# A change to a kernel

A Trainium2 kernel in Tile for eight cores. Each change is traced through the code before it is run; then its result is given, and at the end why.

## The inputs

From the reference program:

~~~python
kernel_name = 'mk_prb_d1_jaxref_r8_21286a'
~~~

The reference program's inputs, by name, type and shape, before any split over the cores:

~~~text
L0_attn_x: bfloat16 [4, 1024, 128]
L0_attn_Wqkv: bfloat16 [128, 384]
L0_attn_Wproj: bfloat16 [128, 128]
L0_ffn_Wg: bfloat16 [128, 512]
L0_ffn_bg: bfloat16 [512]
L0_ffn_Wu: bfloat16 [128, 512]
L0_ffn_bu: bfloat16 [512]
L0_ffn_Wd: bfloat16 [512, 128]
L0_ffn_bd: bfloat16 [128]
L0_ffn_Wq: bfloat16 [128, 512]
L0_ffn_keys: bfloat16 [4, 64, 2, 64]
L0_ffn_down_embed: bfloat16 [512, 128]
L0_ffn_up_embed: bfloat16 [512, 128]
~~~

## The kernel

This version passes the check below.

~~~python
import numpy as np
import ml_dtypes
import concourse.bass as bass
import concourse.tile as tile
from concourse import mybir
BF = mybir.dt.bfloat16
F32 = mybir.dt.float32
I32 = mybir.dt.int32
ALU = mybir.AluOpType
ACTF = mybir.ActivationFunctionType
AX = mybir.AxisListType
ET = mybir.EngineType
NH, DH, C = 16, 8, 128
T = 1024
NKT = 8
SCALE = 1.0 / float(np.sqrt(8.0))
LIMIT = 75.0 * float(np.sqrt(8.0))
def input_shard_spec():
    return {"L0_attn_x": (("core_a", "core_b"), None, None)}
def _tables():
    bf = ml_dtypes.bfloat16
    hm = (np.arange(128)[:, None] // DH == np.arange(NH)[None, :]).astype(np.float32)
    hm8 = (np.arange(128)[:, None] % 64 // DH == np.arange(8)[None, :]).astype(np.float32)
    con = np.concatenate([np.eye(128, dtype=np.float32), hm, hm8], axis=1)
    inv = 1.0 / 10000.0 ** (np.arange(0, DH, 2, dtype=np.float32) / DH)
    fr = np.arange(T, dtype=np.float32)[None, :] * inv[:, None]
    cos = np.tile(np.repeat(np.cos(fr), 2, axis=0), (NH, 1))
    sin = np.tile(np.repeat(np.sin(fr), 2, axis=0), (NH, 1))
    rope = np.stack([cos, sin], axis=1)
    par = np.repeat(np.array([[0.0], [1.0]], np.float32), NH, axis=1)
    return con.astype(bf), rope.astype(bf), par.astype(bf)
def kernel(tc: tile.TileContext, ins: dict, outs: list) -> None:
    nc = tc.nc
    out = outs[0]
    con_np, rope_np, par_np = _tables()
    con_d = nc.inline_tensor(con_np, name="c_con")
    rope_d = nc.inline_tensor(rope_np, name="c_rope")
    par_d = nc.inline_tensor(par_np, name="c_par")
    eng = {ET.PE, ET.Activation, ET.DVE, ET.Pool, ET.SP}
    with (
        tc.sbuf_pool(name="const", bufs=1) as cp,
        tc.sbuf_pool(name="work", bufs=2) as wp,
        tc.sbuf_pool(name="pp", bufs=8) as ppool,
        tc.psum_pool(name="sc", bufs=2) as scp,
        tc.psum_pool(name="ya", bufs=2) as yap,
        tc.psum_pool(name="ms", bufs=2) as msp,
        tc.manual_schedule(engines=eng),
    ):
        x_sb = cp.tile([128, NKT, C], BF, name="x_sb")
        xv = ins["L0_attn_x"][0].rearrange("(p kt) c -> p kt c", kt=NKT)
        nc.sync.dma_start(out=x_sb[:, 0:4, :], in_=xv[:, 0:4, :])
        nc.scalar.dma_start(out=x_sb[:, 4:8, :], in_=xv[:, 4:8, :])
        con = cp.tile([128, 136 + NH], BF, name="con")
        nc.sync.dma_start(out=con[:], in_=con_d[:])
        ident = con[:, 0:128]
        hm = con[:, 128 : 128 + NH]
        hm8 = con[:, 128 + NH : 136 + NH]
        wqkv = cp.tile([128, 384], BF, name="wqkv")
        nc.sync.dma_start(out=wqkv[:], in_=ins["L0_attn_Wqkv"][:, :])
        down = cp.tile([128, 4, 128], BF, name="down")
        nc.sync.dma_start(out=down[:], in_=ins["L0_ffn_down_embed"].rearrange("(p a) d -> p a d", a=4))
        wq = cp.tile([128, 512], BF, name="wq")
        nc.sync.dma_start(out=wq[:], in_=ins["L0_ffn_Wq"][:, :])
        rope = cp.tile([128, 2, T], BF, name="rope")
        nc.sync.dma_start(out=rope[:], in_=rope_d[:])
        keys = cp.tile([128, 2, 128], BF, name="keys")
        nc.sync.dma_start(out=keys[:], in_=ins["L0_ffn_keys"].rearrange("h k p n -> (h k) (p n)").rearrange("(a r) f -> r a f", a=2))
        wg = cp.tile([128, 512], BF, name="wg")
        nc.sync.dma_start(out=wg[:], in_=ins["L0_ffn_Wg"][:, :])
        bgu = cp.tile([128, 8], BF, name="bgu")
        nc.sync.dma_start(out=bgu[:, 0:4], in_=ins["L0_ffn_bg"].rearrange("(p a) -> p a", a=4))
        nc.sync.dma_start(out=bgu[:, 4:8], in_=ins["L0_ffn_bu"].rearrange("(p a) -> p a", a=4))
        wu = cp.tile([128, 512], BF, name="wu")
        nc.sync.dma_start(out=wu[:], in_=ins["L0_ffn_Wu"][:, :])
        wd = cp.tile([128, 4, 128], BF, name="wd")
        nc.sync.dma_start(out=wd[:], in_=ins["L0_ffn_Wd"].rearrange("(p a) d -> p a d", a=4))
        up = cp.tile([128, 4, 128], BF, name="up")
        nc.sync.dma_start(out=up[:], in_=ins["L0_ffn_up_embed"].rearrange("(p a) d -> p a d", a=4))
        par_sp = nc.sync.partition_id() % 2
        par_act = nc.scalar.partition_id() % 2
        par_dve = nc.vector.partition_id() % 2
        parow = cp.tile([1, NH], BF, name="parow")
        nc.sync.dma_start(out=parow[:], in_=par_d[bass.ds(par_sp, 1)])
        xo = cp.tile([128, 4, C], BF, name="xo")
        xov = ins["L0_attn_x"][0].rearrange("(g p two) c -> two p g c", two=2, p=128)
        nc.sync.dma_start(out=xo[:], in_=xov[bass.ds(par_sp, 1)].rearrange("o p g c -> (o p) g c"))
        wproj = cp.tile([128, 128], BF, name="wproj")
        nc.sync.dma_start(out=wproj[:], in_=ins["L0_attn_Wproj"][:, :])
        bd = cp.tile([128, 128], BF, name="bd")
        nc.sync.dma_start(out=bd[:], in_=ins["L0_ffn_bd"][:].unsqueeze(0).to_broadcast([128, 128]))
        wz = cp.tile([128, 512], BF, name="wz")
        nc.gpsimd.memset(wz[:], 0.0)
        eps = cp.tile([128, 1], F32, name="eps")
        nc.gpsimd.memset(eps[:], 1e-5)
        xnT = cp.tile([128, T + 8], BF, name="xnT")
        nc.gpsimd.memset(xnT[:, 0:1], 0.0)
        vaug = cp.tile([128, NKT, NH, 9], BF, name="vaug")
        nc.gpsimd.memset(vaug[:, :, :, 8:9], 1.0)
        pz = [cp.tile([128, NH, 128], BF, name=f"pz{i}") for i in range(2)]
        wrot = cp.tile([128, 256], BF, name="wrot")
        hmx = cp.tile([128, 8, 128], BF, name="hmx")
        dact = cp.tile([128, 1], F32, name="dact")
        nc.scalar.activation(out=dact[:], in_=eps[:], func=ACTF.Sqrt)
        dummy = scp.tile([128, 512], F32, name="dummy", tag="sc")
        def heat(n):
            for _ in range(n):
                nc.tensor.matmul(dummy[:], lhsT=wz[:, 0:128], rhs=wz[:], start=True, stop=True)
        st = cp.tile([128, NKT, 6], F32, name="st")
        mv = cp.tile([128, NKT, 2], F32, name="mv")
        sd = cp.tile([128, NKT], F32, name="sd")
        rstd = cp.tile([128, NKT], F32, name="rstd")
        nmr = cp.tile([128, NKT], F32, name="nmr")
        xn = cp.tile([128, NKT, C], BF, name="xn")
        downT = cp.tile([128, 4, 128], BF, name="downT")
        wqT = cp.tile([128, 4, 128], BF, name="wqT")
        keysT = cp.tile([128, 256], BF, name="keysT")
        wqs = cp.tile([128, 4, 128], BF, name="wqs")
        wqk = cp.tile([128, 512], BF, name="wqk")
        bcol = cp.tile([128, 8], F32, name="bcol")
        def bst(kt):
            nc.vector.bn_stats(out=st[:, kt, :], in_=x_sb[:, kt, :])
        def bag(kt):
            nc.vector.bn_aggr(out=mv[:, kt, :], in_=st[:, kt, :])
        def sq(hf):
            ks = slice(hf * 4, hf * 4 + 4)
            nc.scalar.activation(out=sd[:, ks], in_=mv[:, ks, 1], func=ACTF.Sqrt, bias=eps[:])
        def rcp(hf):
            ks = slice(hf * 4, hf * 4 + 4)
            nc.vector.reciprocal(out=rstd[:, ks], in_=sd[:, ks])
        def norm(kt, e):
            e.tensor_scalar(out=xn[:, kt, :], in0=x_sb[:, kt, :], scalar1=mv[:, kt, 0:1], scalar2=rstd[:, kt : kt + 1], op0=ALU.subtract, op1=ALU.mult)
        def norm_act(kt):
            nc.scalar.activation(out=xn[:, kt, :], in_=x_sb[:, kt, :], func=ACTF.Identity, scale=rstd[:, kt : kt + 1], bias=nmr[:, kt : kt + 1])
        heat(6)
        wv2 = wqkv[:, 0:256].rearrange("p (i two) -> p i two", two=2)
        wr2 = wrot[:].rearrange("p (i two) -> p i two", two=2)
        nc.gpsimd.tensor_scalar(out=wr2[:, :, 0], in0=wv2[:, :, 1], scalar1=-1.0, scalar2=None, op0=ALU.mult)
        nc.gpsimd.tensor_copy(out=wr2[:, :, 1], in_=wv2[:, :, 0])
        for kt in range(4):
            bst(kt)
        for kt in range(4):
            bag(kt)
        sq(0)
        bst(4)
        bst(5)
        rcp(0)
        bst(6)
        nc.vector.scalar_tensor_tensor(out=nmr[:, 0:1], in0=mv[:, 0, 0:1], scalar=-1.0, in1=rstd[:, 0:1], op0=ALU.mult, op1=ALU.mult)
        bst(7)
        for kt in range(4, 8):
            bag(kt)
        norm(3, nc.gpsimd)
        pd = msp.tile([128, 4, 128], BF, name="pd", tag="ms")
        for c in range(4):
            nc.tensor.transpose(out=pd[:, c, :], in_=down[:, c, :], identity=ident)
        nc.scalar.copy(out=downT[:], in_=pd[:])
        norm_act(0)
        sq(1)
        nc.scalar.activation(out=dact[:], in_=eps[:], func=ACTF.Silu)
        norm(1, nc.vector)
        norm(2, nc.vector)
        rcp(1)
        norm(7, nc.gpsimd)
        norm(4, nc.vector)
        norm(5, nc.vector)
        norm(6, nc.vector)
        nc.gpsimd.tensor_copy(out=wqs[:].rearrange("d h (p n) -> d p h n", p=2), in_=wq[:].rearrange("d (p h n) -> d p h n", p=2, h=4))
        heat(3)
        pts = [yap.tile([128, 4, 128], BF, name="pt", tag="ya") for _ in range(2)]
        for kt in (0, 1, 2, 3):
            nc.tensor.transpose(out=pts[0][:, kt, :], in_=xn[:, kt, :], identity=ident)
        heat(1)
        for kt in (4, 5, 6, 7):
            nc.tensor.transpose(out=pts[1][:, kt % 4, :], in_=xn[:, kt, :], identity=ident)
        pk = msp.tile([128, 2, 128], BF, name="pk", tag="ms")
        for a in range(2):
            nc.tensor.transpose(out=pk[:, a, :], in_=keys[:, a, :], identity=ident)
        pw = scp.tile([128, 4, 128], BF, name="pw", tag="sc")
        for h in range(4):
            nc.tensor.transpose(out=pw[:, h, :], in_=wqs[:, h, :], identity=ident)
        heat(3)
        for hf, pr_ in enumerate((par_dve, par_act)):
            ov_ = xnT[:, bass.ds(hf * 4 + 1 - pr_, 1024)].rearrange("c (p k) -> c k p", k=8)[:, 0:4, :]
            if hf == 0:
                nc.vector.tensor_copy(out=ov_, in_=pts[0][:])
            else:
                nc.scalar.copy(out=ov_, in_=pts[1][:])
        nc.vector.tensor_copy(out=wqT[:], in_=pw[:])
        nc.scalar.copy(out=keysT[:], in_=pk[:].rearrange("p a b -> p (a b)"))
        xoT = xnT[:, 0:T].rearrange("c (i two) -> c i two", two=2)[:, :, 1]
        nc.gpsimd.tensor_copy(out=bcol[:], in_=bgu[:])
        nc.gpsimd.tensor_copy(out=hmx[:], in_=hm8.unsqueeze(2).to_broadcast([128, 8, 128]))
        nc.gpsimd.tensor_copy(out=vaug[0:1, 0, :, 8], in_=parow[:])
        for z_ in pz:
            nc.gpsimd.memset(z_[:, :, 0:64], 0.0)
        act = cp.tile([128, 4, 512], BF, name="act")
        se = cp.tile([128, 4, 512], BF, name="se")
        rq = rope[:].rearrange("c s (i two) -> c s i two", two=2)
        q1 = wp.tile([128, 512], BF, name="q1")
        q2 = wp.tile([128, 512], BF, name="q2")
        qr = cp.tile([128, 512], BF, name="qr")
        k1 = wp.tile([128, 1024], BF, name="k1")
        k2 = wp.tile([128, 1024], BF, name="k2")
        kT = cp.tile([128, T], BF, name="kT")
        qz = cp.tile([128, 8, 512], BF, name="qz")
        wg4 = wg[:].rearrange("d (m a) -> d a m", a=4)
        wu4 = wu[:].rearrange("d (m a) -> d a m", a=4)
        sgs = {}
        pus = {}
        def do_ht(c):
            ph = msp.tile([128, 512], F32, name="ph", tag="ms")
            nc.tensor.matmul(ph[:], lhsT=downT[:, c, :], rhs=xoT, start=True, stop=True)
            nc.scalar.activation(out=se[:, c, :], in_=ph[:], func=ACTF.Silu)
        def do_g(c):
            pg = msp.tile([128, 512], F32, name="pg", tag="ms")
            nc.tensor.matmul(pg[:], lhsT=wg4[:, c, :], rhs=xoT, start=True, stop=True)
            sg = cp.tile([128, 512], BF, name=f"sg{c}")
            nc.scalar.activation(out=sg[:], in_=pg[:], func=ACTF.Silu, bias=bcol[:, c : c + 1])
            sgs[c] = sg
        def u_mm(c):
            pus[c] = msp.tile([128, 512], F32, name="pu", tag="ms")
            nc.tensor.matmul(pus[c][:], lhsT=wu4[:, c, :], rhs=xoT, start=True, stop=True)
        def u_ev(c):
            nc.vector.scalar_tensor_tensor(out=act[:, c, :], in0=pus[c][:], scalar=bcol[:, 4 + c : 5 + c], in1=sgs[c][:], op0=ALU.add, op1=ALU.mult)
        def do_qz(g, e):
            s = slice(g * 128, g * 128 + 128)
            e.tensor_tensor(out=qz[:, :, s], in0=qr[:, s].unsqueeze(1).to_broadcast([128, 8, 128]), in1=hmx[:], op=ALU.mult)
        def k_mm(hf, ka, kb):
            s = slice(hf * 512, hf * 512 + 512)
            nc.tensor.matmul(ka, lhsT=wqkv[:, 128:256], rhs=xnT[:, s], start=True, stop=True)
            nc.tensor.matmul(kb, lhsT=wrot[:, 128:256], rhs=xnT[:, s], start=True, stop=True)
        def k_rope(hf, ka, kb):
            s = slice(hf * 512, hf * 512 + 512)
            nc.vector.tensor_tensor(out=k1[:, s], in0=ka, in1=rope[:, 0, s], op=ALU.mult)
            nc.vector.tensor_tensor(out=k2[:, s], in0=kb, in1=rope[:, 1, s], op=ALU.mult)
            nc.vector.tensor_tensor(out=kT[:, s], in0=k1[:, s], in1=k2[:, s], op=ALU.add)
        def v_mm(hf, pv):
            for j in range(4):
                kt = hf * 4 + j
                nc.tensor.matmul(pv[:, j, :, :].rearrange("p h d -> p (h d)"), lhsT=xnT[:, kt * 128 : kt * 128 + 128], rhs=wqkv[:, 256:384], start=True, stop=True)
        def v_ev(hf, pv):
            nc.vector.tensor_copy(out=vaug[:, hf * 4 : hf * 4 + 4, :, 0:8], in_=pv[:])
        xb = cp.tile([128, 4, C], F32, name="xb")
        def do_xb():
            nc.gpsimd.tensor_tensor(out=xb[:], in0=xo[:], in1=bd[:].unsqueeze(1).to_broadcast([128, 4, 128]), op=ALU.add)
        ffn = cp.tile([128, 4, C], F32, name="ffn")
        S = [dict() for _ in range(4)]
        def xo_g(g):
            return xnT[:, g * 256 : g * 256 + 256].rearrange("c (i two) -> c i two", two=2)[:, :, 1]
        def e0(g):
            d = S[g]
            sim = msp.tile([128, 8, 64], F32, name="sim", tag="ms")
            nc.tensor.matmul(sim[:].rearrange("p a b -> p (a b)"), lhsT=xo_g(g), rhs=wqk[:], start=True, stop=True)
            d["sim"] = sim
        def e0v(g):
            d = S[g]
            sim = d["sim"]
            mx = cp.tile([128, 8, 8], F32, name=f"mx{g}")
            for i in range(8):
                nc.vector.max(out=mx[:, i, :], in_=sim[:, i, :])
            cen = cp.tile([128, 352], F32, name=f"cen{g}")
            mxb = mx[:, :, 0:1]
            nc.vector.tensor_tensor(out=cen[:, 0:256].rearrange("p (h k) -> p h k", h=4), in0=sim[:, 4:8, :], in1=mxb[:, 4:8].to_broadcast([128, 4, 64]), op=ALU.subtract)
            nc.vector.tensor_tensor(out=cen[:, 256:288].rearrange("p (h k) -> p h k", h=4), in0=sim[:, 0:4, 0:8], in1=mxb[:, 0:4].to_broadcast([128, 4, 8]), op=ALU.subtract)
            nc.vector.tensor_tensor(out=cen[:, 288:352].rearrange("p (h k) -> p h k", h=8), in0=mx[:], in1=mxb.to_broadcast([128, 8, 8]), op=ALU.subtract)
            d["cen"] = cen
        def e1(g):
            d = S[g]
            ex = cp.tile([128, 352], F32, name=f"ex{g}")
            nc.scalar.activation(out=ex[:], in_=d["cen"][:], func=ACTF.Exp)
            d["ey"] = ex[:, 0:256].rearrange("p (h k) -> p h k", h=4)
            d["e8"] = ex[:, 256:288].rearrange("p (h k) -> p h k", h=4)
            d["et"] = ex[:, 288:352].rearrange("p (h k) -> p h k", h=8)
        def e2a(g):
            d = S[g]
            pr = cp.tile([128, 4, 8, 8], F32, name=f"pr{g}")
            nc.gpsimd.tensor_tensor(out=pr[:], in0=d["et"][:, 0:4, :].unsqueeze(3).to_broadcast([128, 4, 8, 8]), in1=d["et"][:, 4:8, :].unsqueeze(2).to_broadcast([128, 4, 8, 8]), op=ALU.mult)
            d["pr"] = pr
        def e2b(g):
            d = S[g]
            p8 = cp.tile([128, 4, 8], F32, name=f"p8{g}")
            for h in range(4):
                nc.vector.max(out=p8[:, h, :], in_=d["pr"][:, h, :, :].rearrange("p a b -> p (a b)"))
            d["p8"] = p8
        def e2c(g):
            d = S[g]
            z = cp.tile([128, 4], F32, name=f"z{g}")
            nc.vector.tensor_reduce(out=z[:], in_=d["p8"][:], axis=AX.X, op=ALU.add)
            d["z"] = z
        def e2d(g):
            d = S[g]
            rz = cp.tile([128, 4], F32, name=f"rz{g}")
            nc.vector.reciprocal(out=rz[:], in_=d["z"][:])
            d["rz"] = rz
        def e2e(g):
            d = S[g]
            exn = cp.tile([128, 4, 8], F32, name=f"exn{g}")
            nc.gpsimd.tensor_tensor(out=exn[:], in0=d["e8"], in1=d["rz"][:].unsqueeze(2).to_broadcast([128, 4, 8]), op=ALU.mult)
            d["exn"] = exn
            d["E"] = cp.tile([128, 4, 8, 64], F32, name=f"E{g}")
            d["W"] = cp.tile([128, 4, 512], BF, name=f"W{g}")
            d["ws"] = cp.tile([128, 4], F32, name=f"ws{g}")
        def e2t(g):
            d = S[g]
            thr = cp.tile([128, 4], F32, name=f"thr{g}")
            nc.vector.scalar_tensor_tensor(out=thr[:], in0=d["p8"][:, :, 7], scalar=1.0 - 2.0**-20, in1=d["rz"][:], op0=ALU.mult, op1=ALU.mult)
            d["thr"] = thr
        def e3(g, h):
            d = S[g]
            nc.gpsimd.tensor_tensor(out=d["E"][:, h], in0=d["ey"][:, h, :].unsqueeze(1).to_broadcast([128, 8, 64]), in1=d["exn"][:, h, :].unsqueeze(2).to_broadcast([128, 8, 64]), op=ALU.mult)
        def e4(g, h):
            d = S[g]
            e2_ = d["E"][:, h].rearrange("p a b -> p (a b)")
            nc.vector.scalar_tensor_tensor(out=d["W"][:, h, :], in0=e2_, scalar=d["thr"][:, h : h + 1], in1=e2_, op0=ALU.is_ge, op1=ALU.mult, accum_out=d["ws"][:, h : h + 1])
        def e4r(g):
            d = S[g]
            wt = cp.tile([128, 4], F32, name=f"wt{g}")
            nc.gpsimd.tensor_scalar(out=wt[:], in0=d["ws"][:], scalar1=-1.0, scalar2=1.0, op0=ALU.mult, op1=ALU.add)
            nc.gpsimd.tensor_tensor(out=d["W"][:, :, 511], in0=d["W"][:, :, 511], in1=wt[:], op=ALU.add)
        def e5(g):
            d = S[g]
            W4 = d["W"][:].rearrange("p h (m a) -> p h a m", a=4)
            gT = [msp.tile([128, 4, 64], F32, name="gT", tag="ms") for _ in range(2)]
            for c in range(4):
                for h in range(4):
                    for r in range(2):
                        rs_ = slice(r * 64, r * 64 + 64)
                        nc.tensor.matmul(gT[r][:, c, :], lhsT=W4[rs_, h, c, :], rhs=con[rs_, r * 64 : r * 64 + 64], start=(h == 0), stop=(h == 3))
            d["gT"] = gT
        def e5a(g):
            d = S[g]
            A = cp.tile([128, 4, 128], BF, name=f"A{g}")
            for r in range(2):
                o = g * 128 + r * 64
                nc.vector.tensor_tensor(out=A[:, :, r * 64 : r * 64 + 64], in0=d["gT"][r][:], in1=se[:, :, o : o + 64], op=ALU.mult)
            d["A"] = A
        def e6(g):
            d = S[g]
            tsl = slice(g * 128, g * 128 + 128)
            po = msp.tile([128, 128], F32, name="po", tag="ms")
            for c in range(4):
                nc.tensor.matmul(po[:], lhsT=act[:, c, tsl], rhs=wd[:, c, :], start=(c == 0), stop=False)
            for c in range(4):
                nc.tensor.matmul(po[:], lhsT=d["A"][:, c, :], rhs=up[:, c, :], start=False, stop=(c == 3))
            d["po"] = po
        def e6a(g):
            nc.vector.tensor_tensor(out=ffn[:, g, :], in0=S[g]["po"][:], in1=xb[:, g, :], op=ALU.add)
        ysl = cp.tile([128, 4, NH, DH], BF, name="ysl")
        flag = cp.tile([128, 1], I32, name="flag")
        G = {}
        def gd_pool():
            nc.gpsimd.memset(ysl[:], 0.0)
        def gd0():
            mqk = cp.tile([128, 2], F32, name="mqk")
            nc.vector.tensor_reduce(out=mqk[:, 0:1], in_=qr[:], axis=AX.X, op=ALU.max, apply_absolute_value=True)
            G["mqk"] = mqk
        def gd1():
            nc.vector.tensor_reduce(out=G["mqk"][:, 1:2], in_=kT[:], axis=AX.X, op=ALU.max, apply_absolute_value=True)
        def gd2a():
            bnd = cp.tile([128, 128], BF, name="bnd")
            nc.vector.tensor_tensor(out=bnd[:], in0=G["mqk"][:, 0:1].to_broadcast([128, 128]), in1=G["mqk"][:, 1:2].to_broadcast([128, 128]), op=ALU.mult)
            G["bnd"] = bnd
        def gd2b():
            G["pbn"] = msp.tile([128, NH], F32, name="pbn", tag="ms")
            nc.tensor.matmul(G["pbn"][:], lhsT=G["bnd"][:], rhs=hm, start=True, stop=True)
        def gd2c():
            bmx = cp.tile([128, 1], F32, name="bmx")
            nc.vector.tensor_reduce(out=bmx[:], in_=G["pbn"][:], axis=AX.X, op=ALU.max)
            nc.vector.tensor_scalar(out=flag[:], in0=bmx[:], scalar1=LIMIT, scalar2=None, op0=ALU.is_gt)
        def gd_if():
            rv = nc.values_load(flag[0:1, 0:1], engines=[ET.PE, ET.Activation, ET.DVE, ET.Pool, ET.SP], min_val=0, max_val=1)
            with tc.If(rv > 0):
                cm = cp.tile([128, 256], BF, name="cm")
                nc.gpsimd.memset(cm[:], 0.0)
                nc.gpsimd.affine_select(out=cm[:], in_=cm[:], pattern=[[-1, 256]], compare_op=ALU.is_ge, fill=-1e30, base=1, channel_multiplier=2)
                pad = cp.tile([1, NH], BF, name="pad")
                nc.gpsimd.tensor_scalar(out=pad[:], in0=parow[:], scalar1=1e30, scalar2=-1e30, op0=ALU.mult, op1=ALU.add)
                on1 = cp.tile([1, 128], BF, name="on1")
                nc.gpsimd.memset(on1[:], 1.0)
                with tc.For_i(0, NH, 1) as h:
                    qh = wp.tile([128, 4, 128], BF, name="qh")
                    nc.vector.tensor_tensor(out=qh[:], in0=qr[:].rearrange("c (g q) -> c g q", g=4), in1=con[:, bass.ds(h + 128, 1)].unsqueeze(2).to_broadcast([128, 4, 128]), op=ALU.mult)
                    for g in range(4):
                        n = 256 * (g + 1)
                        halves = [(a, min(512, n - a)) for a in range(0, n, 512)]
                        rm = wp.tile([128, 2], F32, name="rm")
                        sls = []
                        for i, (a, w) in enumerate(halves):
                            sl = msp.tile([128, 512], F32, name="sl", tag="ms")
                            last = a + w == n
                            nc.tensor.matmul(sl[:, 0:w], lhsT=qh[:, g, :], rhs=kT[:, a : a + w], start=True, stop=False, skip_group_check=True)
                            if last:
                                nc.tensor.matmul(sl[:, w - 256 : w], lhsT=ident, rhs=cm[:], start=False, stop=(a > 0), skip_group_check=True)
                            if a == 0:
                                nc.tensor.matmul(sl[:, 0:1], lhsT=on1[:], rhs=pad[:, 0:1], start=False, stop=True, skip_group_check=True)
                            nc.vector.tensor_reduce(out=rm[:, i : i + 1], in_=sl[:, 0:w], axis=AX.X, op=ALU.max)
                            sls.append(sl)
                        nm = wp.tile([128, 1], F32, name="nm")
                        nc.vector.tensor_reduce(out=nm[:], in_=rm[:, 0 : len(halves)], axis=AX.X, op=ALU.max)
                        nc.vector.tensor_scalar(out=nm[:], in0=nm[:], scalar1=-SCALE, scalar2=None, op0=ALU.mult)
                        pe = wp.tile([128, 1024], BF, name="pe")
                        for sl, (a, w) in zip(sls, halves):
                            nc.scalar.activation(out=pe[:, a : a + w], in_=sl[:, 0:w], func=ACTF.Exp, scale=SCALE, bias=nm[:])
                        pT = msp.tile([128, 8, 128], BF, name="pT", tag="ms")
                        for kt in range(2 * g + 2):
                            nc.tensor.transpose(out=pT[:, kt, :], in_=pe[:, kt * 128 : kt * 128 + 128], identity=ident)
                        pS = wp.tile([128, 8, 128], BF, name="pS")
                        nc.scalar.copy(out=pS[:, 0 : 2 * g + 2, :], in_=pT[:, 0 : 2 * g + 2, :])
                        py = msp.tile([128, 9], F32, name="py", tag="ms")
                        for kt in range(2 * g + 2):
                            nc.tensor.matmul(py[:], lhsT=pS[:, kt, :], rhs=vaug[:, kt, bass.ds(h, 1), :].rearrange("p o e -> p (o e)"), start=(kt == 0), stop=(kt == 2 * g + 1))
                        ry = wp.tile([128, 1], F32, name="ry")
                        nc.vector.reciprocal(out=ry[:], in_=py[:, 8:9])
                        nc.vector.tensor_scalar(out=ysl[:, g, bass.ds(h, 1), :].rearrange("p o e -> p (o e)"), in0=py[:, 0:8], scalar1=ry[:], scalar2=None, op0=ALU.mult)
        chunks = []
        for g in range(4):
            for kt in [2 * g, 2 * g + 1] + list(range(2 * g)):
                if kt == 2 * g + 1:
                    chunks.append((g, kt, 0, 16, 64))
                else:
                    chunks.append((g, kt, 0, 8, 0))
                    chunks.append((g, kt, 8, 16, 0))
        NCH = len(chunks)
        first_of = {}
        last_of = {}
        for n, ch in enumerate(chunks):
            first_of.setdefault(ch[0], n)
            last_of[ch[0]] = n
        scs, Ps, yas = {}, {}, {}
        def score(n):
            g, kt, lo, hi, q0 = chunks[n]
            w = 128 - q0
            nm = (hi - lo) // 2
            m0 = lo // 2
            sc = scp.tile([128, 2, nm, w], F32, name="sc", tag="sc")
            for r in range(2):
                rs_ = slice(r * 64, r * 64 + 64)
                nc.tensor.matmul(sc[:, r], lhsT=kT[rs_, kt * 128 : kt * 128 + 128], rhs=qz[rs_, m0 : m0 + nm, g * 128 + q0 : g * 128 + 128], start=True, stop=True)
            scs[n] = sc
        def expo(n):
            g, kt, lo, hi, q0 = chunks[n]
            if q0 == 0:
                P = ppool.tile([128, 8, 128], BF, name="P")
            else:
                P = pz[g % 2]
            nc.scalar.activation(out=P[:, :, q0:], in_=scs.pop(n)[:].rearrange("p r m q -> p (r m) q"), func=ACTF.Exp, scale=SCALE)
            Ps[n] = P
        def mask(n):
            g, kt, lo, hi, q0 = chunks[n]
            pm = Ps[n][:, :, q0 : q0 + 64]
            nc.gpsimd.affine_select(out=pm, in_=pm, pattern=[[0, hi - lo], [2, 64]], compare_op=ALU.is_ge, fill=0.0, base=1, channel_multiplier=-1)
        done = {}
        def pvm(n, part):
            g, kt, lo, hi, q0 = chunks[n]
            k = done.get(g, 0)
            done[g] = k + 1
            if k == 0:
                yas[g] = [yap.tile([128, NH, 9], F32, name="ya", tag="ya") for _ in range(2)]
            ya = yas[g]
            P = Ps[n]
            nm = (hi - lo) // 2
            js = list(range(hi - lo))
            js = js[part * len(js) // 2 : (part + 1) * len(js) // 2]
            for j in js:
                h = 8 * (j // nm) + lo // 2 + j % nm
                for r in range(2):
                    rs_ = slice(r * 64, r * 64 + 64)
                    nc.tensor.matmul(ya[r][:, h, :], lhsT=P[rs_, j, :], rhs=vaug[rs_, kt, h, :], start=(k == 0 and j == js[0]), stop=(k == npv[g] - 1), skip_group_check=True)
        tl = {}
        def t0a(g):
            ys = cp.tile([128, NH, 9], F32, name=f"ys{g}")
            nc.vector.tensor_copy(out=ys[:], in_=yas[g][0][:])
            tl[g] = ys
        def t0b(g):
            ys = tl[g]
            nc.vector.tensor_tensor(out=ys[:], in0=yas[g][1][:], in1=ys[:], op=ALU.add)
        def t0c(g):
            rs = cp.tile([128, NH], F32, name=f"rs{g}")
            nc.vector.reciprocal(out=rs[:], in_=tl[g][:, :, 8])
            tl[g] = (tl[g], rs)
        def t0d(g):
            ys, rs = tl[g]
            yn = cp.tile([128, NH, DH], BF, name=f"yn{g}")
            nc.vector.tensor_tensor(out=yn[:], in0=ys[:, :, 0:8], in1=rs[:].unsqueeze(2).to_broadcast([128, NH, DH]), op=ALU.mult)
            tl[g] = yn[:].rearrange("p h d -> p (h d)")
        def t1a(g):
            nc.vector.copy_predicated(out=tl[g], mask=flag[:].to_broadcast([128, 128]), data=ysl[:, g].rearrange("p h d -> p (h d)"))
        def t1b(g):
            pyT = msp.tile([128, 128], BF, name="pyT", tag="ms")
            nc.tensor.transpose(out=pyT[:], in_=tl[g], identity=ident)
            tl[g] = pyT
        def t1c(g):
            yT = cp.tile([128, 128], BF, name=f"yT{g}")
            nc.vector.tensor_copy(out=yT[:], in_=tl[g][:])
            tl[g] = yT
        def t2a(g):
            pf = msp.tile([128, 128], F32, name="pf", tag="ms")
            nc.tensor.matmul(pf[:], lhsT=tl[g][:], rhs=wproj[:], start=True, stop=True)
            tl[g] = pf
        resA = cp.tile([128, 3, C], BF, name="resA")
        resB = cp.tile([128, C], BF, name="resB")
        def t2b(g):
            res = resA[:, g, :] if g < 3 else resB[:]
            nc.vector.tensor_tensor(out=res, in0=tl[g][:], in1=ffn[:, g, :], op=ALU.add)
        ov = out.rearrange("b (g p par) c -> g p b (par c)", p=128, par=2)
        def sends(name, parts):
            every = cp.tile([128, len(parts), 8, C], BF, name=name)
            with tc.collective(replica_groups=[list(range(8))], shared_outs=[every[:]], sems=1) as cc:
                (recv,) = cc.sems
                inc = 0
                for i, (g, src) in enumerate(parts):
                    inc += cc.remote_dma_broadcast_einops(every[:, i], src, remote_sem=recv, repeat="R p f -> S p R f")
                cc.wait_inc(recv, inc, acquire=[every[:]])
            for i, (g, src) in enumerate(parts):
                nc.sync.dma_start(out=ov[g], in_=every[:, i].rearrange("p (b par) c -> p b (par c)", par=2))
        def sendA():
            sends("everyA", [(g, resA[:, g, :]) for g in range(3)])
        def sendB():
            sends("everyB", [(3, resB[:])])
        npv = {g: 2 * sum(1 for c in chunks if c[0] == g) for g in range(4)}
        ops = {}
        def op(name, eng_, dur, deps, fn, prio, al=(), fr=()):
            ops[name] = dict(name=name, eng=eng_, dur=dur, deps=list(deps), fn=fn, prio=prio, al=list(al), fr=list(fr))
        PE, ACT, DVE, POOL, SP = "PE", "ACT", "DVE", "POOL", "SP"
        W = {}
        FREE0 = {ACT: 0.3, POOL: 0.5, PE: 0.1, DVE: 0.3}
        SLACK = 0.3
        def mm(out_, lhsT, rhs):
            return lambda: nc.tensor.matmul(out_, lhsT=lhsT, rhs=rhs, start=True, stop=True)
        def ms_mm(key, lhsT, rhs):
            def f():
                W[key] = msp.tile([128, 512], F32, name=key, tag="ms")
                nc.tensor.matmul(W[key][:], lhsT=lhsT, rhs=rhs, start=True, stop=True)
            return f
        def ab_mm(key, c0, rhs):
            def f():
                W[key] = scp.tile([128, 1024], F32, name=key, tag="sc")
                nc.tensor.matmul(W[key][:, 0:512], lhsT=wqkv[:, c0 : c0 + 128], rhs=rhs, start=True, stop=True)
                nc.tensor.matmul(W[key][:, 512:1024], lhsT=wrot[:, c0 : c0 + 128], rhs=rhs, start=True, stop=True)
            return f
        def tt(out_, in0, in1, o_):
            return lambda: nc.vector.tensor_tensor(out=out_, in0=in0() if callable(in0) else in0, in1=in1, op=o_)
        def silu(out_, key, bias=None):
            def f():
                if bias is None:
                    nc.scalar.activation(out=out_, in_=W[key][:], func=ACTF.Silu)
                else:
                    nc.scalar.activation(out=out_, in_=W[key][:], func=ACTF.Silu, bias=bias)
            return f
        for c in range(4):
            sgs[c] = cp.tile([128, 512], BF, name=f"sg{c}")
        def big_mm(key, pool, tag, lhsT, rhs):
            def f():
                W[key] = pool.tile([128, 512], F32, name=key, tag=tag)
                nc.tensor.matmul(W[key][:], lhsT=lhsT, rhs=rhs, start=True, stop=True)
            return f
        for c in range(4):
            tg, pl = ("ya", yap) if c % 2 else ("ms", msp)
            op(f"ht{c}", PE, 0.28, [], big_mm(f"ph{c}", pl, tg, downT[:, c, :], xoT), (0.5, 0.65, 0.8, 0.81)[c], al=[(tg, f"ht{c}")])
            op(f"se{c}", ACT, 0.478, [f"ht{c}"], silu(se[:, c, :], f"ph{c}"), 0.1 * c, fr=[(tg, f"ht{c}")])
            op(f"g{c}", PE, 0.28, ["ht3"], big_mm(f"pg{c}", pl, tg, wg4[:, c, :], xoT), 0.82 + 0.01 * c, al=[(tg, f"g{c}")])
            op(f"sg{c}", ACT, 0.571, [f"g{c}"], silu(sgs[c][:], f"pg{c}", bcol[:, c : c + 1]), 1 + 0.1 * c, fr=[(tg, f"g{c}")])
        op("etab", ACT, 1.38, [f"se{c}" for c in range(4)] + [f"sg{c}" for c in range(4)], lambda: nc.scalar.activation(out=dact[:], in_=eps[:], func=ACTF.Exp), 2)
        op("qab", PE, 0.54, [], ab_mm("qab", 0, xoT), 0.6, al=[("sc", "qab")])
        op("kab", PE, 0.54, ["qab"], ab_mm("kab", 128, xnT[:, 0:512]), 0.7, al=[("sc", "kab")])
        op("q1", DVE, 0.602, ["qab"], tt(q1[:], lambda: W["qab"][:, 0:512], rq[:, 0, :, 1], ALU.mult), 0)
        op("q2", DVE, 0.602, ["qab"], tt(q2[:], lambda: W["qab"][:, 512:1024], rq[:, 1, :, 1], ALU.mult), 0.1, fr=[("sc", "qab")])
        op("qr", DVE, 0.335, ["q1", "q2"], tt(qr[:], q1[:], q2[:], ALU.add), 0)
        op("k01", DVE, 0.602, ["kab"], tt(k1[:, 0:512], lambda: W["kab"][:, 0:512], rope[:, 0, 0:512], ALU.mult), 0.2)
        op("k02", DVE, 0.602, ["kab"], tt(k2[:, 0:512], lambda: W["kab"][:, 512:1024], rope[:, 1, 0:512], ALU.mult), 0.3, fr=[("sc", "kab")])
        op("k0", DVE, 0.335, ["k01", "k02"], tt(kT[:, 0:512], k1[:, 0:512], k2[:, 0:512], ALU.add), 0.25)
        op("ka1", PE, 0.3, [], ms_mm("ka1", wqkv[:, 128:256], xnT[:, 512:1024]), 26, al=[("ms", "ka1")])
        op("kb1", PE, 0.3, [], ms_mm("kb1", wrot[:, 128:256], xnT[:, 512:1024]), 26.1, al=[("ms", "kb1")])
        op("k11", DVE, 0.602, ["ka1"], tt(k1[:, 512:1024], lambda: W["ka1"][:], rope[:, 0, 512:1024], ALU.mult), 3.0, fr=[("ms", "ka1")])
        op("k12", DVE, 0.602, ["kb1"], tt(k2[:, 512:1024], lambda: W["kb1"][:], rope[:, 1, 512:1024], ALU.mult), 3.0, fr=[("ms", "kb1")])
        op("k1", DVE, 0.335, ["k11", "k12"], tt(kT[:, 512:1024], k1[:, 512:1024], k2[:, 512:1024], ALU.add), 3.0)
        for g in range(4):
            op(f"qz{g}", DVE, 0.602, ["qr"], lambda g=g: do_qz(g, nc.vector), (0.1, 0.35, 3.2, 6.5)[g])
        def vmm(hf):
            def f():
                W[f"v{hf}"] = yap.tile([128, 4, NH, DH], F32, name=f"pv{hf}", tag="ya")
                v_mm(hf, W[f"v{hf}"])
            return f
        for hf in range(2):
            op(f"vm{hf}", PE, 0.3, ["g3"], vmm(hf), 0.9 + 0.1 * hf, al=[("ya", f"v{hf}")])
            op(f"v{hf}", DVE, 0.6, [f"vm{hf}"], lambda hf=hf: v_ev(hf, W[f"v{hf}"]), 0.5 + 0.1 * hf, fr=[("ya", f"v{hf}")])
        def r_mm(p):
            W[f"pq{p}"] = msp.tile([128, 256], F32, name="pq", tag="ms")
            ps = slice(p * 64, p * 64 + 64)
            for h in range(4):
                nc.tensor.matmul(W[f"pq{p}"][:, h * 64 : h * 64 + 64], lhsT=wqT[ps, h, :], rhs=keysT[ps, h * 64 : h * 64 + 64], start=True, stop=True)
        for p in range(2):
            op(f"rm{p}", PE, 0.35, [], lambda p=p: r_mm(p), 20 + p, al=[("ms", f"pq{p}")])
            op(f"r{p}", DVE, 0.331, [f"rm{p}"], lambda p=p: nc.vector.tensor_copy(out=wqk[:, p * 256 : p * 256 + 256], in_=W[f"pq{p}"][:]), 0.7, fr=[("ms", f"pq{p}")])
        for c in range(4):
            op(f"um{c}", PE, 0.3, [f"sg{c}"], lambda c=c: u_mm(c), 27 + c, al=[("ms", f"u{c}")])
            op(f"u{c}", DVE, 0.663, [f"um{c}", f"sg{c}"], lambda c=c: u_ev(c), 5 + 0.1 * c, fr=[("ms", f"u{c}")])
        op("xb", POOL, 1.1, ["mask0", "mask1", "mask2"], do_xb, 8)
        op("ysl0", POOL, 0.46, ["mask0", "mask1", "mask2"], gd_pool, 7)
        for g in range(4):
            op(f"e0m{g}", PE, 0.45, ["r0", "r1"], lambda g=g: e0(g), 25 + 3 * g, al=[("ms", f"sim{g}")])
            op(f"e0v{g}", DVE, 1.65, [f"e0m{g}"], lambda g=g: e0v(g), 2 + 0.8 * g, fr=[("ms", f"sim{g}")])
            op(f"e1{g}", ACT, 0.39, [f"e0v{g}", "etab"], lambda g=g: e1(g), -1)
            op(f"pr{g}", POOL, 0.57, [f"e1{g}"], lambda g=g: e2a(g), 1)
            op(f"p8{g}", DVE, 0.54, [f"pr{g}"], lambda g=g: e2b(g), 1)
            op(f"z{g}", DVE, 0.1, [f"p8{g}"], lambda g=g: e2c(g), 1)
            op(f"rz{g}", DVE, 0.094, [f"z{g}"], lambda g=g: e2d(g), 1)
            op(f"thr{g}", DVE, 0.073, [f"rz{g}", f"exn{g}"], lambda g=g: e2t(g), 1.2)
            op(f"exn{g}", POOL, 0.195, [f"rz{g}"], lambda g=g: e2e(g), 1)
            for h in range(4):
                op(f"E{g}{h}", POOL, 0.995, [f"exn{g}"], lambda g=g, h=h: e3(g, h), 2 + g + 0.1 * h)
                op(f"W{g}{h}", DVE, 0.663, [f"E{g}{h}", f"thr{g}"], lambda g=g, h=h: e4(g, h), 2.5 + g)
            op(f"wr{g}", POOL, 0.45, [f"W{g}{h}" for h in range(4)], lambda g=g: e4r(g), 1)
            op(f"gT{g}", PE, 0.55, [f"wr{g}"], lambda g=g: e5(g), 24 + 5 * g, al=[("ms", f"gTa{g}"), ("ms", f"gTb{g}")])
            op(f"A{g}", DVE, 0.67, [f"gT{g}"] + [f"se{c}" for c in range(4)], lambda g=g: e5a(g), 1.3, fr=[("ms", f"gTa{g}"), ("ms", f"gTb{g}")])
            op(f"po{g}", PE, 0.7, [f"A{g}"] + [f"u{c}" for c in range(4)], lambda g=g: e6(g), 23 + 5 * g, al=[("ms", f"po{g}")])
            op(f"ffn{g}", DVE, 0.2, [f"po{g}", "xb"], lambda g=g: e6a(g), 1.3, fr=[("ms", f"po{g}")])
        op("gd0", DVE, 0.602, ["qr"], gd0, 4.5)
        op("gd1", DVE, 1.135, ["k0", "k1", "gd0"], gd1, 4.5)
        op("gd2a", DVE, 0.2, ["gd1"], gd2a, 2)
        op("gd2b", PE, 0.25, ["gd2a"], gd2b, 21, al=[("ms", "pbn")])
        op("flag", DVE, 0.29, ["gd2b"], gd2c, 1, fr=[("ms", "pbn")])
        op("gd_if", "ALL", 0.45, ["flag", "ysl0", "v0", "v1"], gd_if, 0)
        for n, (g, kt, lo, hi, q0) in enumerate(chunks):
            kd = "k0" if kt < 4 else "k1"
            op(f"sc{n}", PE, 0.33, [kd, f"qz{g}"] + ([f"sc{n - 1}"] if n else []), lambda n=n: score(n), 0, al=[("sc", f"s{n}")])
            op(f"ex{n}", ACT, 0.904, [f"sc{n}", "etab"] + ([f"ex{n - 1}"] if n else []), lambda n=n: expo(n), n, fr=[("sc", f"s{n}")])
            src = f"ex{n}"
            if kt >= 2 * g:
                op(f"mask{n}", POOL, 0.607 if q0 == 0 else 1.089, [src], lambda n=n: mask(n), 0)
                src = f"mask{n}"
            for part in range(2):
                name = f"pv{n}_{part}"
                deps = [src, f"v{kt // 4}"]
                al = []
                first = first_of[g] + (3 if g else 0)
                fname = f"pv{first}_0"
                if name == fname:
                    al = [("ya", f"ya{g}0"), ("ya", f"ya{g}1")]
                    if g:
                        deps.append(f"t0b{g - 1}")
                else:
                    deps.append(fname)
                op(name, PE, 0.21, deps, lambda n=n, part=part: pvm(n, part), 40 + n * 0.1, al=al)
        for g in range(4):
            ns = [n for n, c in enumerate(chunks) if c[0] == g]
            pvs = [f"pv{n}_{part}" for n in ns for part in range(2)]
            op(f"t0a{g}", DVE, 0.22, pvs, lambda g=g: t0a(g), 0.01)
            op(f"t0b{g}", DVE, 0.22, [f"t0a{g}"], lambda g=g: t0b(g), 0.01, fr=[("ya", f"ya{g}0"), ("ya", f"ya{g}1")])
            op(f"t0c{g}", DVE, 0.17, [f"t0b{g}"], lambda g=g: t0c(g), 0.9)
            op(f"t0d{g}", DVE, 0.2, [f"t0c{g}"], lambda g=g: t0d(g), 0.9)
            op(f"t1a{g}", DVE, 0.2, [f"t0d{g}", "gd_if"], lambda g=g: t1a(g), 3)
            op(f"t1b{g}", PE, 0.35, [f"t1a{g}"], lambda g=g: t1b(g), 22 + 5 * g, al=[("ms", f"pyT{g}")])
            op(f"t1c{g}", DVE, 0.13, [f"t1b{g}"], lambda g=g: t1c(g), 1.4, fr=[("ms", f"pyT{g}")])
            op(f"t2a{g}", PE, 0.35, [f"t1c{g}", f"ffn{g}"], lambda g=g: t2a(g), 22 + 5 * g, al=[("ms", f"pf{g}")])
            op(f"t2b{g}", DVE, 0.2, [f"t2a{g}"], lambda g=g: t2b(g), 1.4, fr=[("ms", f"pf{g}")])
        masks = [o for o in ops if o.startswith("mask")]
        op("sendA", POOL, 2.5, [f"t2b{g}" for g in range(3)] + masks + ["wr3"], sendA, 50)
        op("sendB", POOL, 2.5, ["t2b3", "sendA"], sendB, 51)
        bufs = {"sc": 2, "ya": 2, "ms": 2}
        slots = {p: [0.0] * b for p, b in bufs.items()}
        count = {p: 0 for p in bufs}
        where = {}
        freet = {e: FREE0.get(e, 0.0) for e in (PE, ACT, DVE, POOL, SP)}
        end = {}
        todo = dict(ops)
        order = []
        INF = 1e9
        while todo:
            best = {}
            for o in todo.values():
                if any(d not in end for d in o["deps"]):
                    continue
                e = o["eng"]
                t = 0.0 if e == "ALL" else freet[e]
                for d in o["deps"]:
                    de = ops[d]["eng"]
                    lat = 0.0 if de == e == PE else (0.13 if de == e else 0.25 if de == PE else 0.2)
                    t = max(t, end[d] + lat)
                cnt = dict(count)
                for p, k in o["al"]:
                    t = max(t, slots[p][cnt[p] % bufs[p]])
                    cnt[p] += 1
                if o["eng"] == "ALL":
                    t = max([t] + slots["ms"])
                elif "flag" in end and "gd_if" not in end and any(p == "ms" for p, k in o["al"]):
                    t = INF
                if t < INF:
                    best.setdefault(e, []).append((t, o["prio"], o["name"]))
            pick = None
            for e, cands in best.items():
                tmin = min(c[0] for c in cands)
                if e == PE:
                    nxt = [c[0] for c in cands if c[2].startswith("sc")]
                    if nxt:
                        r = min(nxt)
                        keep = [c for c in cands if c[2].startswith("sc") or c[0] + ops[c[2]]["dur"] <= r + SLACK]
                        cands = keep
                        tmin = min(c[0] for c in cands)
                c = min((c for c in cands if c[0] <= tmin + 0.08), key=lambda c: (c[1], c[0]))
                if pick is None or c[0] < pick[0]:
                    pick = c
            t, _, name = pick
            o = todo.pop(name)
            if o["eng"] == "ALL":
                for e in (PE, ACT, DVE, POOL):
                    freet[e] = max(freet[e], t) + 0.45
                end[name] = t + 0.45
            else:
                end[name] = t + o["dur"]
                freet[o["eng"]] = end[name]
            for p, k in o["al"]:
                s_ = count[p] % bufs[p]
                count[p] += 1
                where[(p, k)] = s_
                slots[p][s_] = INF
            for p, k in o["fr"]:
                slots[p][where[(p, k)]] = end[name] + 0.2
            order.append((t, name))
        for _, name in order:
            ops[name]["fn"]()
~~~

## The check

Each version is built for the chip and then run in the instruction-level simulator with its race detector on. The run must end, and the outputs must be finite and agree with the reference within bounds. A version can fail by a data race, a semaphore race, a deadlock, NaN or inf, wrong values, a read of memory that it has not written, or a refusal by the build. The simulator fills memory that was never written with NaN and refuses most reads of bytes that still belong to an earlier tile. Tile gives a tile its slot at its first write; tiles of one tag take their slots in the order in which the code first writes them, while other ready work may be reordered; a deadlock over slots is found when the kernel is built. The race detector takes semaphore waits and drains, with what follows from them, as order. Queue order serves between TensorE's matmuls and transposes, except in the row-tile case below; on another engine it does not order a compute instruction's write after an earlier compute instruction's read, whatever the distance. It also counts as data races, when nothing orders them, two engines on one PSUM bank and 32-partition quadrant, reads included; two matmuls from different row tiles of one tiling mode into one bank and quadrant; and two Pool instructions in which different Q7 cores both read or both write the same 16 partitions, the cores being counted from each operand's start partition. A wait on an engine's compute instruction covers its earlier compute instructions. Most reads of SBUF or PSUM bytes last written under another tensor's name are refused, padding included.

## Change 1, to the kernel above

~~~diff
--- before.py
+++ after.py
@@ -40,7 +40,7 @@
     with (
         tc.sbuf_pool(name="const", bufs=1) as cp,
         tc.sbuf_pool(name="work", bufs=2) as wp,
-        tc.sbuf_pool(name="pp", bufs=8) as ppool,
+        tc.sbuf_pool(name="pp", bufs=10) as ppool,
         tc.psum_pool(name="sc", bufs=2) as scp,
         tc.psum_pool(name="ya", bufs=2) as yap,
         tc.psum_pool(name="ms", bufs=2) as msp,
@@ -525,6 +525,8 @@
         W = {}
         FREE0 = {ACT: 0.3, POOL: 0.5, PE: 0.1, DVE: 0.3}
         SLACK = 0.3
+        NPB = 10
+        AGE = 3.0
         def mm(out_, lhsT, rhs):
             return lambda: nc.tensor.matmul(out_, lhsT=lhsT, rhs=rhs, start=True, stop=True)
         def ms_mm(key, lhsT, rhs):
@@ -624,7 +626,7 @@
         for n, (g, kt, lo, hi, q0) in enumerate(chunks):
             kd = "k0" if kt < 4 else "k1"
             op(f"sc{n}", PE, 0.33, [kd, f"qz{g}"] + ([f"sc{n - 1}"] if n else []), lambda n=n: score(n), 0, al=[("sc", f"s{n}")])
-            op(f"ex{n}", ACT, 0.904, [f"sc{n}", "etab"] + ([f"ex{n - 1}"] if n else []), lambda n=n: expo(n), n, fr=[("sc", f"s{n}")])
+            op(f"ex{n}", ACT, 0.904, [f"sc{n}", "etab"] + ([f"ex{n - 1}"] if n else []), lambda n=n: expo(n), n, al=[("P", n)] if q0 == 0 else [], fr=[("sc", f"s{n}")])
             src = f"ex{n}"
             if kt >= 2 * g:
                 op(f"mask{n}", POOL, 0.607 if q0 == 0 else 1.089, [src], lambda n=n: mask(n), 0)
@@ -641,7 +643,9 @@
                         deps.append(f"t0b{g - 1}")
                 else:
                     deps.append(fname)
-                op(name, PE, 0.21, deps, lambda n=n, part=part: pvm(n, part), 40 + n * 0.1, al=al)
+                if part:
+                    deps.append(f"pv{n}_0")
+                op(name, PE, 0.21, deps, lambda n=n, part=part: pvm(n, part), 40 + n * 0.1, al=al, fr=[("P", n)] if part and q0 == 0 else [])
         for g in range(4):
             ns = [n for n, c in enumerate(chunks) if c[0] == g]
             pvs = [f"pv{n}_{part}" for n in ns for part in range(2)]
@@ -657,7 +661,7 @@
         masks = [o for o in ops if o.startswith("mask")]
         op("sendA", POOL, 2.5, [f"t2b{g}" for g in range(3)] + masks + ["wr3"], sendA, 50)
         op("sendB", POOL, 2.5, ["t2b3", "sendA"], sendB, 51)
-        bufs = {"sc": 2, "ya": 2, "ms": 2}
+        bufs = {"sc": 2, "ya": 2, "ms": 2, "P": NPB}
         slots = {p: [0.0] * b for p, b in bufs.items()}
         count = {p: 0 for p in bufs}
         where = {}
@@ -675,7 +679,7 @@
                 t = 0.0 if e == "ALL" else freet[e]
                 for d in o["deps"]:
                     de = ops[d]["eng"]
-                    lat = 0.0 if de == e == PE else (0.13 if de == e else 0.25 if de == PE else 0.2)
+                    lat = 0.0 if de == e and e in (PE, ACT) else (0.13 if de == e else 0.25 if de == PE else 0.2)
                     t = max(t, end[d] + lat)
                 cnt = dict(count)
                 for p, k in o["al"]:
@@ -697,7 +701,10 @@
                         keep = [c for c in cands if c[2].startswith("sc") or c[0] + ops[c[2]]["dur"] <= r + SLACK]
                         cands = keep
                         tmin = min(c[0] for c in cands)
-                c = min((c for c in cands if c[0] <= tmin + 0.08), key=lambda c: (c[1], c[0]))
+                key = lambda c: (c[1], c[0])
+                if e == PE:
+                    key = lambda c: (c[1] - (AGE * (freet[PE] - max(end[d] for d in ops[c[2]]["deps"])) if c[2].startswith("pv") else 0.0), c[0])
+                c = min((c for c in cands if c[0] <= tmin + 0.08), key=key)
                 if pick is None or c[0] < pick[0]:
                     pick = c
             t, _, name = pick
~~~

### Trace

**Step 1. The hunks in order.**
- `ppool` goes from `bufs=8` to `bufs=10`. SBUF only, tag `P`.
- `NPB = 10` and `AGE = 3.0` are new Python constants.
- `ex{n}` gets `al=[("P", n)] if q0 == 0 else []`: the order planner now counts slots of `P`.
- `pv{n}_1` gets the dependency `pv{n}_0` and `fr=[("P", n)]` when `q0 == 0`.
- `bufs` in the planner gains `"P": NPB`.
- The latency between two ACT operations becomes 0.0 in the planner.
- On PE the choice key subtracts `AGE` times the waiting time from the priority of `pv` operations.
No instruction, operand, shape, PSUM tile or semaphore is added. Only the emission order and one buffer count change.

**Step 2. Space.** `P` is `[128, 8, 128]` BF, 2048 bytes per partition, so two more cost 4096 bytes. The big entries are `E` 4×8192, `W` 4×4096, `cen` and `ex` 8×1408, `pz` 2×4096, `qz` 8192, `act` and `se` 8192, the two receive tiles 8192, about 23 KB for `work`, and 20480 for `pp`. With the rest the sum is roughly 197,000 bytes, while the SBUF page leaves about 208 KiB (212,992 bytes). The margin is some 16 KB, so the tiles fit.

**Step 3. Does the new Python run?** The key lambda evaluates `max(end[d] for d in ops[c[2]]["deps"])` only for names that start with `pv`. These are only `pv{n}_{part}`, whose `deps` start as `[src, f"v{kt // 4}"]` and are never empty. A candidate reaches `best` only if every dependency is in `end`, so no lookup fails. `key` is used at once, in the same trip. The `key` in `big_mm` and its kin is a parameter, not this name. `where[("P", n)]` is set when `ex{n}` is picked, and `pv{n}_1` follows `ex{n}` through `src`. The code runs.

**Step 4. Can the planner run out of candidates over `P`?** The chunks are g0: 0–2, g1: 3–9, g2: 10–20, g3: 21–35, with diagonal chunks 2, 5, 12, 23 on `pz`. The first ten `P` holders are chunks 0, 1, 3, 4, 6, 7, 8, 9, 10, 11. Chunk 13 is the eleventh and needs slot 0, freed by `pv0_1`. That needs `pv0_0`, `mask0` and `v0`, none of which needs `ex13`.
For a middle trip, chunk 22 has index 19 and takes slot 9 from chunk 11. `pv11_1` needs `pv13_0` (the first one of g2, `first_of[g] + 3`), `mask11`, and `t0b1` behind that first one. Chunk 13 is well before 22.
At the end, chunk 35 has index 31, slot 1, held before by index 21, which is chunk 25. Its PVs need `pv24_0` and `t0b2`, all from exponentials up to 24. The first PV of a group lies at most three chunks after its start, and the distance is ten `P` holders. No cycle.

**Step 5. Does the order agree with the real pool?** `ex{n}` depends on `ex{n-1}`, so `P` tiles are first written in chunk order, and `count[p] % bufs[p]` gives the same rotation. A slot stays `INF` until `pv{n}_1` is picked, and `pv{n}_1` comes after `pv{n}_0` and after the mask. Every accessor of the old tile is therefore emitted before the new first write, which removes the slot-deadlock risk for `P`. Tile supplies the wait of the ACT write on the PE reads. `expo` writes all of `P[:, :, 0:]`, so the mask and matmuls read no stale bytes.

**Step 6. `pz` has no slot accounting. Can a PV read it after a later overwrite?** `pz[0]` is written by `ex2` and `ex12`, and `pz[1]` by `ex5` and `ex23`. For `pz[1]`, step 4 shows `ex22` follows `pv11_1`, which follows `pv13_0`, `t0b1` and so all PVs of g1, including `pv5`. That pair is forced.
For `pz[0]`, `ex12` comes after `ex11`, and the first ten holders need no freed slot, so nothing forces `pv2_0` and `pv2_1` ahead of it. Times must decide. `etab` ends after eight SiLUs and a load, near 6. `ex0` starts about there, and at 0.904 each `ex12` starts near 17. `ex2` ends near 9; `mask2` has priority 0 on Pool, lasts 1.089 and should end near 10 to 11. `v0` has DVE priority 0.5, ahead of the `e0v` work.
`pv2` then needs two slots of 0.21 on PE, where each exponential leaves about 0.57 beside a score. The keep rule admits 0.21 against `SLACK = 0.3`, and the other PE work is limited by two `ms` slots. The age term now favours waiting PVs. About six microseconds of room remain, so `pv2` comes first, though by timing rather than by a dependency.

**Step 7. Does the age term upset the PSUM accumulation?** In `pvm`, `k` is counted at emission, and `start=(k == 0 and j == js[0])` must fall on the first emitted PV of the group. All others carry `deps.append(fname)`, so `pv{first}_0` is first whatever the priority. `stop` falls on the last, with `npv[g]` unchanged. The first start clears the bank's bits and later columns overwrite and set them, as the PSUM page states for one first flag per bank. The halves `r` go to separate tiles `ya[0]` and `ya[1]`, so row tiles share no bank.

**Step 8. `ya`, `ms` and the conditional.** `vm1` and the pair for g0 compete for `ya`. `vm1` has priority 1.0 against about 40 and is ready after `g3`, long before `mask0`, so it goes first. Even with negative aged priorities, scores win back PE once the finite ready PVs are emitted. `gd_if` still waits for finite `ms` slots, and new `ms` allocations are held while `flag` is in `end`. Each holder is freed by an operation that allocates no `ms`, so the wait ends.

**Step 9. Is the zero ACT latency a lost wait?** `lat` feeds only `t` in the planner. Synchronisation comes from Tile's tracking of the emitted instructions. Every pick still requires its dependencies in `end`, so producers precede consumers: `e1` after `e0v` and `etab`, `A` after `se`, `t1a` after `gd_if`, scores after `k0`/`k1` and `qz`. `sendA` keeps its dependencies on all masks and `wr3`, so no Pool work lands behind the collective except `sendB`.

**Step 10. Weighing.** Nothing found fails. The riskiest point is the reuse of `pz[0]` by `ex12` ahead of `pv2`, which would give wrong values. It is held by the chain `[f"ex{n - 1}"]` with nine exponentials between, against PVs that the new key brings forward. The new slot reuse is closed by `fr=[("P", n)] if part and q0 == 0` with the dependency `pv{n}_0`. The forecast is a pass.

Verdict before the run: it passes the check (chance of passing: 90 in 100).

### Result

The version passed the check.

## Why change 1 passed

A near version deadlocked:

~~~text
concourse.bass_interp.DeadlockException: Deadlock detected!
Tile P_1473 (needed by I-1474, InstActivation from kernel.py::446) is waiting for a slot of tag 'P' (without tag= or offset=, a tile's tag is its name) of pool 'pp' (bufs=8); all of that tag's slots are held by P_1181, P_1221, P_1235, P_1286, P_1329, P_1359, P_1370, P_1405.
Tile sc_1495 (needed by I-1496, InstMatmult from kernel.py::438) is waiting for a slot of tag 'sc' (without tag= or offset=, a tile's tag is its name) of pool 'sc' (bufs=2); all of that tag's slots are held by sc_1425, sc_1476.
If the tiles on a line above must be live at the same time, raise bufs= for their tag or give some of them another tag.
[cut]
~~~

From that version to this one (the hunks that bear on the fault; one other is left out):

~~~diff
--- before.py
+++ after.py
@@ -41,5 +41,5 @@
         tc.sbuf_pool(name="const", bufs=1) as cp,
         tc.sbuf_pool(name="work", bufs=2) as wp,
-        tc.sbuf_pool(name="pp", bufs=8) as ppool,
+        tc.sbuf_pool(name="pp", bufs=10) as ppool,
         tc.psum_pool(name="sc", bufs=2) as scp,
         tc.psum_pool(name="ya", bufs=2) as yap,
@@ -526,4 +526,6 @@
         FREE0 = {ACT: 0.3, POOL: 0.5, PE: 0.1, DVE: 0.3}
         SLACK = 0.3
+        NPB = 10
+        AGE = 3.0
         def mm(out_, lhsT, rhs):
             return lambda: nc.tensor.matmul(out_, lhsT=lhsT, rhs=rhs, start=True, stop=True)
@@ -625,5 +627,5 @@
             kd = "k0" if kt < 4 else "k1"
             op(f"sc{n}", PE, 0.33, [kd, f"qz{g}"] + ([f"sc{n - 1}"] if n else []), lambda n=n: score(n), 0, al=[("sc", f"s{n}")])
-            op(f"ex{n}", ACT, 0.904, [f"sc{n}", "etab"] + ([f"ex{n - 1}"] if n else []), lambda n=n: expo(n), n, fr=[("sc", f"s{n}")])
+            op(f"ex{n}", ACT, 0.904, [f"sc{n}", "etab"] + ([f"ex{n - 1}"] if n else []), lambda n=n: expo(n), n, al=[("P", n)] if q0 == 0 else [], fr=[("sc", f"s{n}")])
             src = f"ex{n}"
             if kt >= 2 * g:
@@ -642,5 +644,7 @@
                 else:
                     deps.append(fname)
-                op(name, PE, 0.21, deps, lambda n=n, part=part: pvm(n, part), 40 + n * 0.1, al=al)
+                if part:
+                    deps.append(f"pv{n}_0")
+                op(name, PE, 0.21, deps, lambda n=n, part=part: pvm(n, part), 40 + n * 0.1, al=al, fr=[("P", n)] if part and q0 == 0 else [])
         for g in range(4):
             ns = [n for n, c in enumerate(chunks) if c[0] == g]
@@ -658,5 +662,5 @@
         op("sendA", POOL, 2.5, [f"t2b{g}" for g in range(3)] + masks + ["wr3"], sendA, 50)
         op("sendB", POOL, 2.5, ["t2b3", "sendA"], sendB, 51)
-        bufs = {"sc": 2, "ya": 2, "ms": 2}
+        bufs = {"sc": 2, "ya": 2, "ms": 2, "P": NPB}
         slots = {p: [0.0] * b for p, b in bufs.items()}
         count = {p: 0 for p in bufs}
~~~

The easiest place to break is the tag `P`. `expo` makes a new `P` tile whenever `q0 == 0`, and the old tile's slot is free only after both its `pv` parts. Engine order is fixed by the planner, so an `ex` planned ahead of the `pv` that frees its slot blocks ACT.

The near version had `bufs=8`, and its planner's `bufs` had no `P`, so nothing kept an `ex` behind that `pv`. The message shows the cycle's ends: `P_1473`, needed by `I-1474`, an activation, finds eight holders. `sc_1495` then finds `sc_1425` and `sc_1476` holding both slots, which exponentials must free. The freeing `pv` matmuls, likely queued on PE behind that score, never run; the message does not name them.

Here `al=[("P", n)]` marks a planner slot `INF`, and `fr=[("P", n)]` on `pv{n}_1`, with `deps.append(f"pv{n}_0")`, releases it. No `ex` is emitted before its slot's last reader. `NPB` equals the pool's 10. The deciding rule comes from the code and the message; no program reached a chip.

The kernel before the change also had eight uncounted buffers. Only its planned order, with 0.13 between ACT operations, protected it. The near version already carries the 0.0 latency: no printed hunk changes it, and the one left out must hold the key that uses `AGE`. As far as the printed hunks show, that latency is the only line by which the near version differs from the kernel before the change, so it is likely what let exponentials run ahead.

The trace in hindsight. The forecast was right. Step 5 decided it, with step 4's hand run: in the planner, chunk 13 is the eleventh `P` holder and reuses chunk 0's slot, chunk 22 reuses chunk 11's, and chunk 35 reuses chunk 25's; the recount agrees. Step 6 rested on estimated times: no dependency puts `pv2` before `ex12` on `pz[0]`, and nine exponentials lie between. The passing run settles that open doubt for this plan's values in the simulator, not for another set of durations. Step 10 ranked that `pz[0]` reuse above the `P` slots, where the near version actually failed.

To carry over. When a kernel's own planner fixes the engine order, check that every rotating tag, SBUF tags included, is counted with the pool's real `bufs` and released only by the tile's last accessor. A change to a planner latency alone can turn an uncounted tag into a deadlock.
